# Deeper pipeline between the two matrix products: weight loads issued two steps ahead, activation transposes and second product one step later, four-deep quantised rings, GpSimd weight-split progress counted per step

A Trainium2 kernel in raw Bass, reviewed for correctness before it was run.

## The reference

~~~python
import numpy as np
import jax
import jax.numpy as jnp
def _softmax(x, axis=-1):
    return jax.nn.softmax(x, axis=axis)
def _gelu(x):
    return jax.nn.gelu(x, approximate=True)
def _silu(x):
    return jax.nn.silu(x)
def _sigmoid(x):
    return jax.nn.sigmoid(x)
def _layernorm(x, axis=-1, eps=1e-05):
    m = jnp.mean(x, axis=axis, keepdims=True)
    v = jnp.var(x, axis=axis, keepdims=True)
    return (x - m) / jnp.sqrt(v + eps)
def _scatter_add(tgt, idx, src, axis=0):
    return tgt.at[idx].add(src)
def _segment_sum(src, seg, n):
    return jax.ops.segment_sum(src, seg, n)
kernel_name = 'mk_adaln_ffn_d1_seqx_r2_3c370b'
def setup_inputs(seed: int=0):
    np.random.seed(seed)
    _w = jnp.asarray
    def _rec_inputs():
        import jax
        import jax.numpy as jnp
        _rk = jax.random.key(seed)
        x = -0.0003929 + 0.9999 * jax.random.normal(jax.random.fold_in(_rk, 1), (128, 128, 512), jnp.float32)
        _lenS = 128 - jax.random.randint(jax.random.fold_in(_rk, 7), (128,), 0, max(1, 128 // 4) + 1, jnp.int32)
        _lenS2 = 128 - jax.random.randint(jax.random.fold_in(_rk, 8), (128,), 0, max(1, 128 // 4) + 1, jnp.int32)
        itok_B_0_63 = jax.random.randint(jax.random.fold_in(_rk, 11), (128,), 0, 64, jnp.int32)
        return (x, itok_B_0_63)
    x, itok_B_0_63 = _rec_inputs()
    def _L0_cond_setup():
        import jax, jax.numpy as jnp
        import numpy as np
        NUM_CATEGORIES = 64
        INPUT_DIM = 512
        HIDDEN_DIM = 512
        B = 128
        S = 64
        key = jax.random.key(seed)
        kx, kc, kw = jax.random.split(key, 3)
        x = jax.random.normal(kx, (B, S, INPUT_DIM), dtype=jnp.float32)
        cat_ids = jax.random.randint(kc, (B,), 0, NUM_CATEGORIES, dtype=jnp.int32)
        W = 0.02 * jax.random.normal(kw, (NUM_CATEGORIES, INPUT_DIM, HIDDEN_DIM), dtype=jnp.float32)
        b = jnp.zeros((NUM_CATEGORIES, HIDDEN_DIM), dtype=jnp.float32)
        return {'x': x, 'cat_ids': cat_ids, 'W': W, 'b': b}
    _L0_cond_all = _L0_cond_setup()
    _L0_cond_in = {k: v for k, v in _L0_cond_all.items() if k in ('W', 'b')}
    del _L0_cond_all
    def _L0_ffn_setup():
        import jax, jax.numpy as jnp
        import numpy as np
        EPS = 1e-08
        key = jax.random.key(seed)
        kx, kw = jax.random.split(key)
        x = jax.random.normal(kx, (8, 2048, 512), dtype=jnp.float32)
        weight = jax.random.normal(kw, (512, 512), dtype=jnp.float32) * (1.0 / np.sqrt(512))
        return {'x': x, 'weight': weight}
    _L0_ffn_all = _L0_ffn_setup()
    _L0_ffn_in = {k: v for k, v in _L0_ffn_all.items() if k in ('weight',)}
    del _L0_ffn_all
    return {'x': x, 'itok_B_0_63': itok_B_0_63, 'L0_cond_W': _L0_cond_in['W'], 'L0_cond_b': _L0_cond_in['b'], 'L0_ffn_weight': _L0_ffn_in['weight']}
def reference(x, itok_B_0_63, L0_cond_W, L0_cond_b, L0_ffn_weight):
    import jax
    import jax.numpy as jnp
    def _L0_cond_ref(x, cat_ids, W, b):
        import jax, jax.numpy as jnp
        import numpy as np
        NUM_CATEGORIES = 64
        INPUT_DIM = 512
        HIDDEN_DIM = 512
        B = 128
        S = 64
        selected_W = W[cat_ids]
        selected_b = b[cat_ids]
        out = jnp.einsum('bsd,bdh->bsh', x, selected_W) + selected_b[:, None, :]
        return out
    def _L0_ffn_ref(x, weight):
        import jax, jax.numpy as jnp
        import numpy as np
        EPS = 1e-08
        w_scale = jnp.mean(jnp.abs(weight)) + EPS
        u = weight / w_scale
        w_quant = u + jax.lax.stop_gradient(jnp.clip(jnp.round(u), -1.0, 1.0) - u)
        a_scale = jnp.max(jnp.abs(x), axis=-1, keepdims=True) + EPS
        z = jnp.clip(x / a_scale * 127.0, -128.0, 127.0)
        a_quant = z + jax.lax.stop_gradient(jnp.round(z) - z)
        y = jnp.einsum('bsi,oi->bso', a_quant, w_quant)
        y = y * (w_scale * a_scale / 127.0)
        return y
    x = x + _L0_ffn_ref(_L0_cond_ref(x, itok_B_0_63, L0_cond_W, L0_cond_b), L0_ffn_weight)
    return x
_drawn_inputs = setup_inputs
def setup_inputs(seed=0):
    import zlib
    import numpy as np
    out = dict(_drawn_inputs(seed))
    spreads = {'L0_cond_b': (0.0, 0.1)}
    factors = {}
    for name, (base, spread) in spreads.items():
        noise = np.random.default_rng([zlib.crc32(name.encode()), seed]).standard_normal(out[name].shape)
        drawn = base * np.exp(spread * noise) if base else spread * noise
        out[name] = jnp.asarray(drawn.astype(out[name].dtype))
    for name, factor in factors.items():
        out[name] = (out[name] * factor).astype(out[name].dtype)
    return out
~~~

## The kernel before

This version passed the check below.

~~~python
import concourse.bass as bass
from concourse import mybir
from contextlib import ExitStack
F32 = mybir.dt.float32
F32R = mybir.dt.float32r
BF16 = mybir.dt.bfloat16
I32 = mybir.dt.int32
ALU = mybir.AluOpType
ACT = mybir.ActivationFunctionType
AX = mybir.AxisListType
P = 128
EPS = 1e-8
LEVELS = 127.0
ROUNDER = 1.5 * 2.0**23
NEW, W_OFFSET, BIAS_OFFSET, CATEGORY, COLUMNS = 0, 1, 2, 3, 4
def adaln_ffn(nc, x, itok, cond_w, cond_b, ffn_w, out):
    B, S, D = x.shape
    C, _, H = cond_w.shape
    O = ffn_w.shape[0]
    assert B == P and S == P and ffn_w.shape[1] == H and O == D
    KD, KH, KO = D // P, H // P, O // P
    U = 8
    W_RING, BIAS_RING, XT_RING, OUT_RING, Q_RING, PS_RING, STAT_RING = 4, 8, 4, 4, 2, 2, 4
    W_AHEAD, X_AHEAD, MM2_BEHIND = 3, 2, 2
    W_FREE = KD * H
    QUARTER = W_FREE // 4
    ACT_COLUMNS = W_FREE // 2
    POOL_COLUMNS = W_FREE // 4
    ctx = ExitStack()
    with ctx:
        def sb(name, shape, dt=F32):
            return ctx.enter_context(nc.sbuf_tensor("sb_" + name, shape, dt))
        def sem(name):
            return ctx.enter_context(nc.semaphore(name))
        w_raw = sb("w_raw", [P, W_RING * W_FREE])
        w_hi = sb("w_hi", [P, W_RING * W_FREE], F32R)
        w_lo = sb("w_lo", [P, W_RING * W_FREE], F32R)
        bias = sb("bias", [P, BIAS_RING * H])
        x_in = sb("x_in", [P, U, D])
        xT_hi = sb("xT_hi", [P, XT_RING, D], F32R)
        xT_lo = sb("xT_lo", [P, XT_RING, D], F32R)
        a_rounded = sb("a_rounded", [P, Q_RING, H])
        a_int = sb("a_int", [P, Q_RING, H], BF16)
        aT = sb("aT", [P, Q_RING, H], BF16)
        y_out = sb("y_out", [P, OUT_RING, O])
        absmax = sb("absmax", [P, STAT_RING])
        a_step = sb("a_step", [P, STAT_RING])
        a_inv = sb("a_inv", [P, STAT_RING])
        y_scale = sb("y_scale", [P, STAT_RING])
        ident = sb("ident", [P, P])
        ident_bf = sb("ident_bf", [P, P], BF16)
        ones = sb("ones", [P, P])
        rounder = sb("rounder", [P, 1])
        free_index = sb("free_index", [P, P])
        part_index = sb("part_index", [P, 1])
        cat_row_i = sb("cat_row_i", [P, B], I32)
        cat_col_i = sb("cat_col_i", [P, 1], I32)
        cat_row = sb("cat_row", [P, B])
        cat_col = sb("cat_col", [P, 1])
        key_row = sb("key_row", [P, B])
        key_col = sb("key_col", [P, 1])
        key_below = sb("key_below", [P, B])
        cat_below = sb("cat_below", [P, B])
        n_below = sb("n_below", [P, 1])
        rank = sb("rank", [P, 1])
        is_first = sb("is_first", [P, 1], BF16)
        later_cat = sb("later_cat", [P, B], BF16)
        place = sb("place", [P, B], BF16)
        cat_col_bf = sb("cat_col_bf", [P, 1], BF16)
        part_index_bf = sb("part_index_bf", [P, 1], BF16)
        n_cats_below = sb("n_cats_below", [P, 1], I32)
        slots = sb("slots", [P, 2], I32)
        w_offset_col = sb("w_offset_col", [P, 1], BF16)
        bias_offset_col = sb("bias_offset_col", [P, 1], BF16)
        table = sb("table", [1, B, COLUMNS], I32)
        element_table = sb("element_table", [1, B], I32)
        ffn_abs = sb("ffn_abs", [P, KO * H], BF16)
        ffn_raw = sb("ffn_raw", [P, KO, H])
        ffn_sum = sb("ffn_sum", [P, 1])
        w_scale = sb("w_scale", [P, 1])
        w_inv = sb("w_inv", [P, 1])
        ffn_plus = sb("ffn_plus", [P, KO, H], BF16)
        ffn_minus = sb("ffn_minus", [P, KO, H], BF16)
        ffn_tern = sb("ffn_tern", [P, KO, H], BF16)
        ffnT = sb("ffnT", [P, KH, O], BF16)
        marks = sb("marks", [P, 3])
        def ps(name, dt=F32):
            return ctx.enter_context(nc.psum_tensor("ps_" + name, [P, 512], dt))
        xT_ps = [ps(f"xT{n}") for n in range(PS_RING)]
        cond_ps = [ps(f"cond{n}") for n in range(PS_RING)]
        y_ps = [ps(f"y{n}") for n in range(PS_RING)]
        aT_ps = [ctx.enter_context(nc.psum_tensor(f"ps_aT{n}", [P, 1024], BF16)) for n in range(PS_RING)]
        ids_loaded = sem("ids_loaded")
        ffn_loaded = sem("ffn_loaded")
        x_loaded = [sem(f"x_loaded{n}") for n in range(U)]
        w_loaded = [sem(f"w_loaded{n}") for n in range(U)]
        stored = [sem(f"stored{n}") for n in range(OUT_RING)]
        consts_done = sem("consts_done")
        start_dve = sem("start_dve")
        placed = sem("placed")
        offsets_there = sem("offsets_there")
        ffn_summed = sem("ffn_summed")
        ffn_ternary = sem("ffn_ternary")
        table_done = sem("table_done")
        elements_done = sem("elements_done")
        counts_mm_done = sem("counts_mm_done")
        elements_mm_done = sem("elements_mm_done")
        table_mm_done = sem("table_mm_done")
        ffn_sum_mm_done = sem("ffn_sum_mm_done")
        ffn_T_done = sem("ffn_T_done")
        ffn_T_moved = sem("ffn_T_moved")
        banks_opened = sem("banks_opened")
        start_hi_done = sem("start_hi_done")
        start_lo_done = sem("start_lo_done")
        pool_w_done = sem("pool_w_done")
        xT_done = sem("xT_done")
        x_hi_done = sem("x_hi_done")
        dve_hi_done = sem("dve_hi_done")
        x_lo_done = sem("x_lo_done")
        bias_seeded = sem("bias_seeded")
        cond_mm_done = sem("cond_mm_done")
        absmax_done = sem("absmax_done")
        a_step_done = sem("a_step_done")
        a_inv_done = sem("a_inv_done")
        y_scale_done = sem("y_scale_done")
        a_rounded_done = sem("a_rounded_done")
        a_taken = sem("a_taken")
        a_int_done = sem("a_int_done")
        aT_done = sem("aT_done")
        aT_moved = sem("aT_moved")
        y_mm_done = sem("y_mm_done")
        y_done = sem("y_done")
        cond_w_v = cond_w.rearrange("c (k p) h -> c p k h", p=P)
        block = ctx.enter_context(nc.Block())
        def row_of(eng, step, first, n):
            _, values = nc.values_load_multi_w_load_instructions(
                table[0:1, bass.ds(step, 1), first:first + n].rearrange("a s c -> a (s c)"),
                engines=[eng.engine], skip_runtime_bounds_check_because=
                "the table's entries are clamped or ranks among 128 when it is computed")
            return values
        def bounded(eng, value, most):
            return nc.s_assert_within(value, 0, most, skip_runtime_bounds_check_because=
                                      "the table's entries are clamped categories, ranks and slots")
        def element_of(eng, step):
            _, (element,) = nc.values_load_multi_w_load_instructions(
                element_table[0:1, bass.ds(step, 1)], engines=[eng.engine],
                skip_runtime_bounds_check_because="the elements of the table are ranks among 128")
            return bounded(eng, element, B - 1)
        def w_slot(eng, step):
            new, offset = row_of(eng, step, NEW, 2)
            return bounded(eng, new, 1), bounded(eng, offset, (W_RING - 1) * W_FREE)
        def over_steps(eng, body):
            for u in range(U):
                body(0, u, True, False)
            with eng.Fori(1, B // U - 1) as group:
                r0 = eng.snap(group * U)
                for u in range(U):
                    body(r0, u, False, False)
            for u in range(U):
                body(B - U, u, False, True)
        @block.sync
        def _(sp):
            sp.dma_start(cat_row_i[:, :], itok.rearrange("(a b) -> a b", a=1).to_broadcast([P, B])).then_inc(ids_loaded, 16)
            sp.dma_start(cat_col_i[:, :], itok.rearrange("(p a) -> p a", a=1)).then_inc(ids_loaded, 16)
            sp.dma_start(ffn_raw[:, :, :], ffn_w.rearrange("(k p) h -> p k h", p=P)).then_inc(ffn_loaded, 16)
            sp.wait_ge(elements_done, 1)
            def store(step, u):
                element = element_of(sp, step)
                sp.dma_start(out[bass.ds(element, 1), :, :].rearrange("a s o -> (a s) o"),
                             y_out[:, u % OUT_RING, :]).then_inc(stored[u % OUT_RING], 16)
            def load_x(step, u):
                element = element_of(sp, step)
                sp.dma_start(x_in[:, u, :],
                             x[bass.ds(element, 1), :, :].rearrange("a s d -> (a s) d")).then_inc(x_loaded[u], 16)
            load_x(0, 0)
            load_x(1, 1)
            sp.wait_ge(table_done, 1)
            def body(r0, u, first, last):
                r = r0 + u
                if not first:
                    sp.wait_ge(y_done, r - (U - 1))
                    store(r - U, u)
                new, w_offset, bias_offset, category = row_of(sp, r, NEW, 4)
                new = bounded(sp, new, 1)
                w_offset = bounded(sp, w_offset, (W_RING - 1) * W_FREE)
                bias_offset = bounded(sp, bias_offset, (BIAS_RING - 1) * H)
                category = bounded(sp, category, C - 1)
                with sp.If(new > 0):
                    if first and u >= W_RING:
                        if u - W_RING < W_AHEAD:
                            sp.wait_ge(start_lo_done, min(u - W_RING + 1, 2))
                            sp.wait_ge(pool_w_done, min(u - W_RING + 1, 2))
                        else:
                            sp.wait_ge(absmax_done, u - W_RING - W_AHEAD + 2)
                    if not first or u - W_RING >= W_AHEAD:
                        sp.wait_ge(a_int_done, r - W_RING - W_AHEAD + 2)
                    sp.dma_start(
                        w_raw[:, bass.ds(w_offset, W_FREE)].rearrange("p (k h) -> p k h", k=KD),
                        cond_w_v[bass.ds(category, 1), :, :, :].rearrange("c p k h -> (c p) k h"),
                    ).then_inc(w_loaded[u], 16)
                    sp.dma_start(bias[:, bass.ds(bias_offset, H)],
                                 cond_b[bass.ds(category, 1), :].to_broadcast([P, H])).then_inc(w_loaded[u], 16)
                with sp.Else():
                    sp.sem_inc(w_loaded[u], 32)
                if not first or u >= 2:
                    load_x(r, u)
            over_steps(sp, body)
            for u in range(U):
                sp.wait_ge(y_done, B - U + u + 1)
                store(B - U + u, u)
            for n in range(OUT_RING):
                sp.wait_ge(stored[n], 16 * (B // OUT_RING))
        @block.gpsimd
        def _(pool):
            pool.memset(ident[:, :], 1.0).then_inc(consts_done, 1)
            pool.memset(ones[:, :], 1.0).then_inc(consts_done, 1)
            pool.memset(rounder[:, :], ROUNDER).then_inc(consts_done, 1)
            pool.iota(free_index[:, :], [[1, P]], base=0, channel_multiplier=0,
                      allow_small_or_imprecise_dtypes=True).then_inc(consts_done, 1)
            pool.iota(part_index[:, :], [[1, 1]], base=0, channel_multiplier=1,
                      allow_small_or_imprecise_dtypes=True).then_inc(consts_done, 1)
            pool.wait_ge(consts_done, 5)
            pool.affine_select(out=ident[:, :], in_=ident[:, :], compare_op=ALU.is_equal, fill=0.0,
                               base=0, pattern=[[-1, P]], channel_multiplier=1).then_inc(consts_done, 1)
            def w_low(offset, n=POOL_COLUMNS):
                return pool.tensor_tensor(w_lo[:, bass.ds(offset, n)], w_raw[:, bass.ds(offset, n)],
                                          w_hi[:, bass.ds(offset, n)].bitcast(F32), ALU.subtract)
            pool.wait_ge(table_done, 1)
            pool.wait_ge(start_hi_done, 1)
            w_low(0, QUARTER).then_inc(pool_w_done, 1)
            pool.wait_ge(start_hi_done, 3)
            for step in (1, 2):
                new, offset = w_slot(pool, step)
                with pool.If(new > 0):
                    w_low(offset)
            pool.memset(marks[:, 0:1], 0.0).then_inc(pool_w_done, 1)
            def body(r0, u, first, last):
                r = r0 + u
                pool.wait_ge(a_rounded_done, r + 1)
                pool.sem_inc(a_taken, 1)
                pool.tensor_scalar(a_int[:, u % Q_RING, :], a_rounded[:, u % Q_RING, :],
                                   -ROUNDER, 1.0, ALU.add, ALU.mult).then_inc(a_int_done, 1)
                if not last or u + W_AHEAD < U:
                    new, offset = w_slot(pool, r + W_AHEAD)
                    with pool.If(new > 0):
                        pool.wait_ge(x_hi_done, r + X_AHEAD + 1)
                        w_low(offset)
            over_steps(pool, body)
        @block.scalar
        def _(act):
            def w_high(offset, n=W_FREE):
                return act.activation(w_hi[:, bass.ds(offset, n)], w_raw[:, bass.ds(offset, n)], ACT.Copy)
            def x_high(step, u):
                act.wait_ge(xT_done, step + 1)
                act.activation(xT_hi[:, u % XT_RING, :], xT_ps[u % PS_RING][:, :], ACT.Copy).then_inc(x_hi_done, 1)
            def seed(step, u):
                (bias_offset,) = row_of(act, step, BIAS_OFFSET, 1)
                bias_offset = bounded(act, bias_offset, (BIAS_RING - 1) * H)
                act.activation(cond_ps[u % PS_RING][:, :], bias[:, bass.ds(bias_offset, H)],
                               ACT.Copy).then_inc(bias_seeded, 1)
            act.wait_ge(consts_done, 3)
            act.activation(marks[:, 1:2], rounder[:, :], ACT.Abs)
            act.wait_ge(elements_mm_done, 1)
            act.activation(element_table[:, :], y_ps[1][0:1, 0:B], ACT.Copy).then_inc(elements_done, 1)
            act.wait_ge(ffn_loaded, 16)
            act.activation(ffn_abs[:, :], ffn_raw[:, :, :].rearrange("p k h -> p (k h)"), ACT.Abs,
                           accum_out=ffn_sum[:, 0:1]).then_inc(ffn_summed, 1)
            x_high(0, 0)
            x_high(1, 1)
            act.wait_ge(w_loaded[0], 32)
            for at in (0, QUARTER):
                w_high(at, QUARTER).then_inc(start_hi_done, 1)
            act.wait_ge(banks_opened, PS_RING)
            seed(0, 0)
            half = KH // PS_RING
            for n in range(PS_RING):
                act.wait_ge(ffn_T_done, n + 1)
                act.activation(ffnT[:, n * half:(n + 1) * half, :].rearrange("p k o -> p (k o)"),
                               aT_ps[n][:, 0:half * O], ACT.Copy).then_inc(ffn_T_moved, 1)
            act.wait_ge(table_done, 1)
            for step in (1, 2):
                new, offset = w_slot(act, step)
                with act.If(new > 0):
                    act.wait_ge(w_loaded[step], 32)
                    w_high(offset)
            act.activation(marks[:, 1:2], rounder[:, :], ACT.Copy).then_inc(start_hi_done, 1)
            act.wait_ge(w_loaded[1], 32)
            seed(1, 1)
            def body(r0, u, first, last):
                r = r0 + u
                if not last or u + W_AHEAD < U:
                    new, offset = w_slot(act, r + W_AHEAD)
                    n = (u + W_AHEAD) % U
                    with act.If(new > 0):
                        act.wait_ge(w_loaded[n], (r + W_AHEAD - n) * (32 // U) + 32)
                        if not first or u:
                            act.wait_ge(cond_mm_done, r)
                        w_high(offset, ACT_COLUMNS)
                if not last or u + X_AHEAD < U:
                    if not first or u >= XT_RING - X_AHEAD:
                        act.wait_ge(cond_mm_done, r + X_AHEAD - XT_RING + 1)
                    x_high(r + X_AHEAD, (u + X_AHEAD) % U)
                def move(step, u):
                    act.wait_ge(aT_done, step + 1)
                    if not first or u >= Q_RING:
                        act.wait_ge(y_mm_done, step - Q_RING + 1)
                    act.activation(aT[:, u % Q_RING, :], aT_ps[u % PS_RING][:, 0:H], ACT.Copy).then_inc(aT_moved, 1)
                if not first or u:
                    move(r - 1, (u - 1) % U)
                if not first or u >= Q_RING:
                    act.wait_ge(a_int_done, r - Q_RING + 1)
                act.wait_ge(a_inv_done, r + 1)
                act.activation(a_rounded[:, u % Q_RING, :], cond_ps[u % PS_RING][:, :], ACT.Identity,
                               bias=rounder[:, 0:1], scale=a_inv[:, u % STAT_RING:u % STAT_RING + 1]).then_inc(a_rounded_done, 1)
                if last and u == U - 1:
                    move(r, u)
                if not last or u + PS_RING < U:
                    act.wait_ge(a_rounded_done, r + 1)
                    seed(r + PS_RING, (u + PS_RING) % U)
            over_steps(act, body)
        @block.vector
        def _(dve):
            begun = [0]
            def begin(instruction):
                begun[0] += 1
                instruction.then_inc(start_dve, 1)
            def done():
                dve.wait_ge(start_dve, begun[0])
            dve.wait_ge(ids_loaded, 32)
            begin(dve.tensor_scalar(cat_col[:, :], cat_col_i[:, :], 0.0, float(C - 1), ALU.max, ALU.min))
            begin(dve.tensor_scalar(cat_row[:, :], cat_row_i[:, :], 0.0, float(C - 1), ALU.max, ALU.min))
            dve.wait_ge(consts_done, 6)
            done()
            begin(dve.scalar_tensor_tensor(key_col[:, :], cat_col[:, :], float(B), part_index[:, :], ALU.mult, ALU.add))
            begin(dve.scalar_tensor_tensor(key_row[:, :], cat_row[:, :], float(B), free_index[:, :], ALU.mult, ALU.add))
            begin(dve.tensor_scalar(cat_below[:, :], cat_row[:, :], cat_col[:, 0:1], None, ALU.is_lt))
            begin(dve.tensor_scalar(later_cat[:, :], cat_row[:, :], cat_col[:, 0:1], None, ALU.is_gt))
            done()
            begin(dve.tensor_copy(cat_col_bf[:, :], cat_col[:, :]))
            begin(dve.tensor_copy(part_index_bf[:, :], part_index[:, :]))
            begin(dve.tensor_scalar(key_below[:, :], key_row[:, :], key_col[:, 0:1], None, ALU.is_lt))
            begin(dve.tensor_reduce(n_below[:, :], cat_below[:, :], AX.X, ALU.add))
            done()
            begin(dve.tensor_reduce(rank[:, :], key_below[:, :], AX.X, ALU.add))
            done()
            begin(dve.tensor_tensor(is_first[:, :], rank[:, :], n_below[:, :], ALU.is_equal))
            dve.tensor_scalar(place[:, :], free_index[:, :], rank[:, 0:1], None, ALU.is_equal).then_inc(placed, 1)
            dve.wait_ge(counts_mm_done, 1)
            begin(dve.tensor_copy(n_cats_below[:, :], xT_ps[0][:, 0:1]))
            done()
            begin(dve.tensor_scalar(slots[:, 0:1], n_cats_below[:, :], W_RING - 1, None, ALU.bitwise_and))
            begin(dve.tensor_scalar(slots[:, 1:2], n_cats_below[:, :], BIAS_RING - 1, None, ALU.bitwise_and))
            done()
            begin(dve.tensor_scalar(w_offset_col[:, :], slots[:, 0:1], float(W_FREE), None, ALU.mult))
            dve.tensor_scalar(bias_offset_col[:, :], slots[:, 1:2], float(H), None, ALU.mult).then_inc(offsets_there, 1)
            begin(dve.tensor_copy(ident_bf[:, :], ident[:, :]))
            dve.wait_ge(table_mm_done, 1)
            dve.tensor_copy(table[:, :, :].rearrange("a b c -> a (b c)"), cond_ps[0][0:1, :]).then_inc(table_done, 1)
            dve.wait_ge(ffn_sum_mm_done, 1)
            begin(dve.tensor_scalar(w_scale[:, :], y_ps[0][:, 0:1], 1.0 / (O * H), EPS, ALU.mult, ALU.add))
            done()
            begin(dve.reciprocal(w_inv[:, :], w_scale[:, :]))
            done()
            begin(dve.tensor_scalar(ffn_plus[:, :, :], ffn_raw[:, :, :], w_inv[:, 0:1], 0.5, ALU.mult, ALU.is_gt))
            begin(dve.tensor_scalar(ffn_minus[:, :, :], ffn_raw[:, :, :], w_inv[:, 0:1], -0.5, ALU.mult, ALU.is_lt))
            done()
            dve.tensor_tensor(ffn_tern[:, :, :], ffn_plus[:, :, :], ffn_minus[:, :, :], ALU.subtract).then_inc(ffn_ternary, 1)
            def w_low(offset, at=POOL_COLUMNS, n=W_FREE - POOL_COLUMNS):
                at = offset + at
                return dve.tensor_tensor(w_lo[:, bass.ds(at, n)], w_raw[:, bass.ds(at, n)],
                                         w_hi[:, bass.ds(at, n)].bitcast(F32), ALU.subtract)
            def x_low(step, u):
                dve.wait_ge(x_hi_done, step + 1)
                n = u % XT_RING
                dve.tensor_tensor(xT_lo[:, n, :], xT_ps[u % PS_RING][:, :], xT_hi[:, n, :].bitcast(F32),
                                  ALU.subtract).then_inc(x_lo_done, 1)
            x_low(0, 0)
            x_low(1, 1)
            dve.wait_ge(w_loaded[0], 32)
            begin(dve.tensor_copy(w_hi[:, 2 * QUARTER:W_FREE], w_raw[:, 2 * QUARTER:W_FREE]))
            done()
            w_low(0, 2 * QUARTER, 2 * QUARTER)
            dve.wait_ge(start_hi_done, 2)
            w_low(0, QUARTER, QUARTER).then_inc(start_lo_done, 1)
            dve.wait_ge(start_hi_done, 3)
            for step in (1, 2):
                new, offset = w_slot(dve, step)
                with dve.If(new > 0):
                    w_low(offset)
            dve.memset(marks[:, 2:3], 0.0).then_inc(start_lo_done, 1)
            def result(step, u, first):
                dve.wait_ge(y_mm_done, step + 1)
                dve.wait_ge(y_scale_done, step + 1)
                if not first or u >= OUT_RING:
                    dve.wait_ge(stored[u % OUT_RING], (step - u % OUT_RING) * (16 // OUT_RING))
                dve.scalar_tensor_tensor(y_out[:, u % OUT_RING, :], y_ps[u % PS_RING][:, :],
                                         y_scale[:, u % STAT_RING:u % STAT_RING + 1], x_in[:, u, :],
                                         ALU.mult, ALU.add).then_inc(y_done, 1)
            def body(r0, u, first, last):
                r = r0 + u
                s = u % STAT_RING
                if not last or u + W_AHEAD < U:
                    new, w_offset = w_slot(dve, r + W_AHEAD)
                dve.wait_ge(cond_mm_done, r + 1)
                dve.tensor_reduce(absmax[:, s:s + 1], cond_ps[u % PS_RING][:, :], AX.X, ALU.max,
                                  apply_absolute_value=True).then_inc(absmax_done, 1)
                dve.wait_ge(absmax_done, r + 1)
                dve.tensor_scalar(a_step[:, s:s + 1], absmax[:, s:s + 1], EPS, 1.0 / LEVELS,
                                  ALU.add, ALU.mult).then_inc(a_step_done, 1)
                dve.wait_ge(a_step_done, r + 1)
                dve.reciprocal(a_inv[:, s:s + 1], a_step[:, s:s + 1]).then_inc(a_inv_done, 1)
                dve.tensor_tensor(y_scale[:, s:s + 1], a_step[:, s:s + 1], w_scale[:, :],
                                  ALU.mult).then_inc(y_scale_done, 1)
                if not last or u + X_AHEAD < U:
                    x_low(r + X_AHEAD, (u + X_AHEAD) % U)
                if not last or u + W_AHEAD < U:
                    n = (u + W_AHEAD) % U
                    with dve.If(new > 0):
                        dve.wait_ge(w_loaded[n], (r + W_AHEAD - n) * (32 // U) + 32)
                        dve.tensor_copy(w_hi[:, bass.ds(w_offset + ACT_COLUMNS, W_FREE - ACT_COLUMNS)],
                                        w_raw[:, bass.ds(w_offset + ACT_COLUMNS, W_FREE - ACT_COLUMNS)]).then_inc(dve_hi_done, 1)
                        dve.wait_ge(dve_hi_done, r + 1)
                        dve.wait_ge(x_hi_done, r + X_AHEAD + 1)
                        w_low(w_offset)
                    with dve.Else():
                        dve.sem_inc(dve_hi_done, 1)
                if not first or u >= MM2_BEHIND:
                    result(r - MM2_BEHIND, (u - MM2_BEHIND) % U, first)
            over_steps(dve, body)
            for u in range(U - MM2_BEHIND, U):
                result(B - U + u, u, False)
        @block.tensor
        def _(pe):
            pe.wait_ge(placed, 1)
            pe.matmul(xT_ps[0][:, 0:1], later_cat[:, :], is_first[:, :], start=True, stop=True).then_inc(counts_mm_done, 1)
            pe.matmul(y_ps[1][0:1, 0:B], part_index_bf[:, 0:1], place[:, :], start=True, stop=True).then_inc(elements_mm_done, 1)
            table_ps = cond_ps[0][0:1, :].rearrange("a (b c) -> a b c", c=COLUMNS)
            pe.matmul(table_ps[:, :, NEW], is_first[:, 0:1], place[:, :], start=True, stop=False, skip_group_check=True)
            pe.matmul(table_ps[:, :, CATEGORY], cat_col_bf[:, 0:1], place[:, :], start=False, stop=False, skip_group_check=True)
            pe.wait_ge(offsets_there, 1)
            pe.matmul(table_ps[:, :, W_OFFSET], w_offset_col[:, 0:1], place[:, :], start=False, stop=False, skip_group_check=True)
            pe.matmul(table_ps[:, :, BIAS_OFFSET], bias_offset_col[:, 0:1], place[:, :], start=False, stop=True,
                      skip_group_check=True).then_inc(table_mm_done, 1)
            def x_transpose(step, u):
                pe.wait_ge(x_loaded[u], (step - u) * (16 // U) + 16)
                for k in range(KD):
                    last = pe.transpose(xT_ps[u % PS_RING][:, k * P:(k + 1) * P], x_in[:, u, k * P:(k + 1) * P], ident[:, :])
                last.then_inc(xT_done, 1)
            pe.wait_ge(ffn_summed, 1)
            pe.matmul(y_ps[0][:, 0:1], ones[:, :], ffn_sum[:, :], start=True, stop=True).then_inc(ffn_sum_mm_done, 1)
            x_transpose(0, 0)
            x_transpose(1, 1)
            pe.wait_ge(ffn_ternary, 1)
            pe.wait_ge(table_done, 1)
            for n in range(PS_RING):
                pe.matmul(cond_ps[n][:, :], ident_bf[:, :], ffn_tern[:, 0, :], start=True, stop=True).then_inc(banks_opened, 1)
            half = KH // PS_RING
            for k in range(KH):
                for o in range(KO):
                    at = (k % half) * O + o * P
                    last = pe.transpose(aT_ps[k // half][:, at:at + P],
                                        ffn_tern[:, o, k * P:(k + 1) * P], ident_bf[:, :])
                if k % half == half - 1:
                    last.then_inc(ffn_T_done, 1)
            def body(r0, u, first, last):
                r = r0 + u
                def second_product(step, u):
                    pe.wait_ge(aT_moved, step + 1)
                    if not first or u >= PS_RING:
                        pe.wait_ge(y_done, step - PS_RING + 1)
                    for k in range(KH):
                        last_mm = pe.matmul(y_ps[u % PS_RING][:, :], aT[:, u % Q_RING, k * P:(k + 1) * P],
                                            ffnT[:, k, :], start=(k == 0), stop=(k == KH - 1))
                    last_mm.then_inc(y_mm_done, 1)
                def a_transpose(step, u):
                    if first and step == 0:
                        pe.wait_ge(ffn_T_moved, PS_RING)
                    pe.wait_ge(a_int_done, step + 1)
                    if not first or u >= PS_RING:
                        pe.wait_ge(aT_moved, step - PS_RING + 1)
                    for k in range(KH):
                        last_t = pe.transpose(aT_ps[u % PS_RING][:, k * P:(k + 1) * P],
                                              a_int[:, u % Q_RING, k * P:(k + 1) * P], ident_bf[:, :])
                    last_t.then_inc(aT_done, 1)
                _, offset = w_slot(pe, r)
                if not last or u + X_AHEAD < U:
                    pe.wait_ge(x_lo_done, r + X_AHEAD - PS_RING + 1)
                    n = (u + X_AHEAD) % U
                    x_transpose(r + X_AHEAD, n)
                pe.wait_ge(x_lo_done, r + 1)
                if first and u < W_AHEAD:
                    pe.wait_ge(start_lo_done, min(u + 1, 2))
                    pe.wait_ge(pool_w_done, min(u + 1, 2))
                pe.wait_ge(bias_seeded, r + 1)
                n = u % XT_RING
                for k in range(KD):
                    x_hi_k = xT_hi[:, n, k * P:(k + 1) * P]
                    x_lo_k = xT_lo[:, n, k * P:(k + 1) * P]
                    w_hi_k = w_hi[:, bass.ds(offset + k * H, H)]
                    w_lo_k = w_lo[:, bass.ds(offset + k * H, H)]
                    ps_cond = cond_ps[u % PS_RING][:, :]
                    pe.matmul(ps_cond, x_hi_k, w_hi_k, start=False, stop=False, skip_group_check=True)
                    pe.matmul(ps_cond, x_hi_k, w_lo_k, start=False, stop=False, skip_group_check=True)
                    last_mm = pe.matmul(ps_cond, x_lo_k, w_hi_k, start=False, stop=(k == KD - 1), skip_group_check=True)
                last_mm.then_inc(cond_mm_done, 1)
                if not first or u >= 1:
                    a_transpose(r - 1, (u - 1) % U)
                if not first or u >= MM2_BEHIND:
                    second_product(r - MM2_BEHIND, (u - MM2_BEHIND) % U)
                if last and u == U - 1:
                    second_product(r - 1, u - 1)
                    a_transpose(r, u)
                    second_product(r, u)
            over_steps(pe, body)
def kernel(x, itok_B_0_63, L0_cond_W, L0_cond_b, L0_ffn_weight):
    import numpy as np
    import concourse.bacc as bacc
    from concourse.bass_utils import run_bass_kernel_spmd
    nc = bacc.Bacc("TRN2", target_bir_lowering=False, num_devices=1)
    arrays, args = {}, []
    given = {"x": x, "itok": itok_B_0_63, "cond_w": L0_cond_W, "cond_b": L0_cond_b, "ffn_w": L0_ffn_weight}
    for name, a in given.items():
        a = np.ascontiguousarray(a)
        arrays[name] = a
        args.append(nc.dram_tensor(name, a.shape, mybir.dt.from_np(a.dtype), kind="ExternalInput").ap())
    out = nc.dram_tensor("out", x.shape, mybir.dt.float32, kind="ExternalOutput").ap()
    adaln_ffn(nc, *args, out)
    return run_bass_kernel_spmd(nc, [arrays], core_ids=[0]).results[0]["out"]
~~~

## The change

The change gives each engine more slack in the step pipeline. Category weights are requested two steps ahead of the store/load body, the transpose of the quantised activations runs two steps behind the first product, and the second product runs three behind, with `Q_RING` raised to 4 to hold the values in flight. The later transpose no longer implies that GpSimd has finished its quarter of `w_lo`, so `pool_w_done` becomes a count that advances once per step, with or without a new category. The tensor engine and the weight loads wait on that count.

~~~diff
--- before.py
+++ after.py
@@ -19,10 +19,10 @@
     O = ffn_w.shape[0]
     assert B == P and S == P and ffn_w.shape[1] == H and O == D
     KD, KH, KO = D // P, H // P, O // P
     U = 8
-    W_RING, BIAS_RING, XT_RING, OUT_RING, Q_RING, PS_RING, STAT_RING = 4, 8, 4, 4, 2, 2, 4
-    W_AHEAD, X_AHEAD, MM2_BEHIND = 3, 2, 2
+    W_RING, BIAS_RING, XT_RING, OUT_RING, Q_RING, PS_RING, STAT_RING = 4, 8, 4, 4, 4, 2, 4
+    LOAD_W_AHEAD, W_AHEAD, X_AHEAD, AT_BEHIND, MM2_BEHIND = 2, 3, 2, 2, 3
     W_FREE = KD * H
     QUARTER = W_FREE // 4
     ACT_COLUMNS = W_FREE // 2
     POOL_COLUMNS = W_FREE // 4
@@ -111,9 +111,8 @@
         ffn_T_moved = sem("ffn_T_moved")
         banks_opened = sem("banks_opened")
         start_hi_done = sem("start_hi_done")
         start_lo_done = sem("start_lo_done")
-        pool_w_done = sem("pool_w_done")
         xT_done = sem("xT_done")
         x_hi_done = sem("x_hi_done")
         dve_hi_done = sem("dve_hi_done")
         x_lo_done = sem("x_lo_done")
@@ -123,8 +122,9 @@
         a_step_done = sem("a_step_done")
         a_inv_done = sem("a_inv_done")
         y_scale_done = sem("y_scale_done")
         a_rounded_done = sem("a_rounded_done")
+        pool_w_done = sem("pool_w_done")
         a_taken = sem("a_taken")
         a_int_done = sem("a_int_done")
         aT_done = sem("aT_done")
         aT_moved = sem("aT_moved")
@@ -171,40 +171,44 @@
             def load_x(step, u):
                 element = element_of(sp, step)
                 sp.dma_start(x_in[:, u, :],
                              x[bass.ds(element, 1), :, :].rearrange("a s d -> (a s) d")).then_inc(x_loaded[u], 16)
-            load_x(0, 0)
-            load_x(1, 1)
-            sp.wait_ge(table_done, 1)
-            def body(r0, u, first, last):
-                r = r0 + u
-                if not first:
-                    sp.wait_ge(y_done, r - (U - 1))
-                    store(r - U, u)
-                new, w_offset, bias_offset, category = row_of(sp, r, NEW, 4)
+            def load_w(step, u, first):
+                new, w_offset, bias_offset, category = row_of(sp, step, NEW, 4)
                 new = bounded(sp, new, 1)
                 w_offset = bounded(sp, w_offset, (W_RING - 1) * W_FREE)
                 bias_offset = bounded(sp, bias_offset, (BIAS_RING - 1) * H)
                 category = bounded(sp, category, C - 1)
                 with sp.If(new > 0):
-                    if first and u >= W_RING:
-                        if u - W_RING < W_AHEAD:
-                            sp.wait_ge(start_lo_done, min(u - W_RING + 1, 2))
-                            sp.wait_ge(pool_w_done, min(u - W_RING + 1, 2))
-                        else:
-                            sp.wait_ge(absmax_done, u - W_RING - W_AHEAD + 2)
-                    if not first or u - W_RING >= W_AHEAD:
-                        sp.wait_ge(a_int_done, r - W_RING - W_AHEAD + 2)
+                    old = step - W_RING
+                    if not first or old >= W_AHEAD:
+                        sp.wait_ge(absmax_done, old - W_AHEAD + 2)
+                    elif old >= 0:
+                        sp.wait_ge(start_lo_done, min(old + 1, 2))
+                    if not first or old >= 0:
+                        sp.wait_ge(pool_w_done, old + 1)
                     sp.dma_start(
                         w_raw[:, bass.ds(w_offset, W_FREE)].rearrange("p (k h) -> p k h", k=KD),
                         cond_w_v[bass.ds(category, 1), :, :, :].rearrange("c p k h -> (c p) k h"),
                     ).then_inc(w_loaded[u], 16)
                     sp.dma_start(bias[:, bass.ds(bias_offset, H)],
                                  cond_b[bass.ds(category, 1), :].to_broadcast([P, H])).then_inc(w_loaded[u], 16)
                 with sp.Else():
                     sp.sem_inc(w_loaded[u], 32)
+            load_x(0, 0)
+            load_x(1, 1)
+            sp.wait_ge(table_done, 1)
+            for step in range(LOAD_W_AHEAD):
+                load_w(step, step, True)
+            def body(r0, u, first, last):
+                r = r0 + u
+                if not first:
+                    sp.wait_ge(y_done, r - (U - 1))
+                    store(r - U, u)
                 if not first or u >= 2:
                     load_x(r, u)
+                if not last or u + LOAD_W_AHEAD < U:
+                    load_w(r + LOAD_W_AHEAD, (u + LOAD_W_AHEAD) % U, first)
             over_steps(sp, body)
             for u in range(U):
                 sp.wait_ge(y_done, B - U + u + 1)
                 store(B - U + u, u)
@@ -228,24 +232,25 @@
             pool.wait_ge(table_done, 1)
             pool.wait_ge(start_hi_done, 1)
             w_low(0, QUARTER).then_inc(pool_w_done, 1)
             pool.wait_ge(start_hi_done, 3)
-            for step in (1, 2):
+            def w_low_if_new(step, wait):
                 new, offset = w_slot(pool, step)
                 with pool.If(new > 0):
-                    w_low(offset)
-            pool.memset(marks[:, 0:1], 0.0).then_inc(pool_w_done, 1)
+                    wait()
+                    w_low(offset).then_inc(pool_w_done, 1)
+                with pool.Else():
+                    pool.sem_inc(pool_w_done, 1)
+            for step in range(1, W_AHEAD):
+                w_low_if_new(step, lambda: None)
             def body(r0, u, first, last):
                 r = r0 + u
                 pool.wait_ge(a_rounded_done, r + 1)
                 pool.sem_inc(a_taken, 1)
                 pool.tensor_scalar(a_int[:, u % Q_RING, :], a_rounded[:, u % Q_RING, :],
                                    -ROUNDER, 1.0, ALU.add, ALU.mult).then_inc(a_int_done, 1)
                 if not last or u + W_AHEAD < U:
-                    new, offset = w_slot(pool, r + W_AHEAD)
-                    with pool.If(new > 0):
-                        pool.wait_ge(x_hi_done, r + X_AHEAD + 1)
-                        w_low(offset)
+                    w_low_if_new(r + W_AHEAD, lambda: pool.wait_ge(x_hi_done, r + X_AHEAD + 1))
             over_steps(pool, body)
         @block.scalar
         def _(act):
             def w_high(offset, n=W_FREE):
@@ -304,17 +309,18 @@
                     act.wait_ge(aT_done, step + 1)
                     if not first or u >= Q_RING:
                         act.wait_ge(y_mm_done, step - Q_RING + 1)
                     act.activation(aT[:, u % Q_RING, :], aT_ps[u % PS_RING][:, 0:H], ACT.Copy).then_inc(aT_moved, 1)
-                if not first or u:
-                    move(r - 1, (u - 1) % U)
+                if not first or u >= AT_BEHIND:
+                    move(r - AT_BEHIND, (u - AT_BEHIND) % U)
                 if not first or u >= Q_RING:
                     act.wait_ge(a_int_done, r - Q_RING + 1)
                 act.wait_ge(a_inv_done, r + 1)
                 act.activation(a_rounded[:, u % Q_RING, :], cond_ps[u % PS_RING][:, :], ACT.Identity,
                                bias=rounder[:, 0:1], scale=a_inv[:, u % STAT_RING:u % STAT_RING + 1]).then_inc(a_rounded_done, 1)
                 if last and u == U - 1:
-                    move(r, u)
+                    for v in range(U - AT_BEHIND, U):
+                        move(B - U + v, v)
                 if not last or u + PS_RING < U:
                     act.wait_ge(a_rounded_done, r + 1)
                     seed(r + PS_RING, (u + PS_RING) % U)
             over_steps(act, body)
@@ -487,11 +493,11 @@
                     pe.wait_ge(x_lo_done, r + X_AHEAD - PS_RING + 1)
                     n = (u + X_AHEAD) % U
                     x_transpose(r + X_AHEAD, n)
                 pe.wait_ge(x_lo_done, r + 1)
+                pe.wait_ge(pool_w_done, r + 1)
                 if first and u < W_AHEAD:
                     pe.wait_ge(start_lo_done, min(u + 1, 2))
-                    pe.wait_ge(pool_w_done, min(u + 1, 2))
                 pe.wait_ge(bias_seeded, r + 1)
                 n = u % XT_RING
                 for k in range(KD):
                     x_hi_k = xT_hi[:, n, k * P:(k + 1) * P]
@@ -502,15 +508,17 @@
                     pe.matmul(ps_cond, x_hi_k, w_hi_k, start=False, stop=False, skip_group_check=True)
                     pe.matmul(ps_cond, x_hi_k, w_lo_k, start=False, stop=False, skip_group_check=True)
                     last_mm = pe.matmul(ps_cond, x_lo_k, w_hi_k, start=False, stop=(k == KD - 1), skip_group_check=True)
                 last_mm.then_inc(cond_mm_done, 1)
-                if not first or u >= 1:
-                    a_transpose(r - 1, (u - 1) % U)
+                if not first or u >= AT_BEHIND:
+                    a_transpose(r - AT_BEHIND, (u - AT_BEHIND) % U)
                 if not first or u >= MM2_BEHIND:
                     second_product(r - MM2_BEHIND, (u - MM2_BEHIND) % U)
                 if last and u == U - 1:
+                    a_transpose(r - 1, u - 1)
+                    second_product(r - 2, u - 2)
+                    a_transpose(r, u)
                     second_product(r - 1, u - 1)
-                    a_transpose(r, u)
                     second_product(r, u)
             over_steps(pe, body)
 def kernel(x, itok_B_0_63, L0_cond_W, L0_cond_b, L0_ffn_weight):
     import numpy as np
~~~

## The check

The check is the build for the chip, then a run in the instruction-level simulator with its race detector on. The run must end, and the outputs must be finite and agree with the reference within bounds. The ways it can end:

A. it passes
B. a data race: two accesses to the same memory (SBUF, PSUM or DRAM) that nothing orders, a PSUM bank conflict among them
C. a semaphore race: a wait that different increments can meet, or an increment or clear that is not ordered with a wait and can change what the wait sees
D. deadlock or hang: instructions wait on each other for ever, whether the build finds the cycle, the simulator stops, or the run times out
E. NaN or inf turns up in an output or on the way
F. wrong values: finite, but they differ from the reference by more than the check allows
G. a read of memory that was never written or still holds another tile's data, or an access out of bounds
H. the build refuses the kernel: no space, an operand or instruction that the hardware rules do not allow, or a check of the builder such as low-precision accumulation
I. the chip stops the program with an error

## The review, before the run

**Space.** The larger Q rings add 8 KiB per partition. The SBUF tensors sum to about 208,800 B against roughly 212,990 B usable, so they fit with about 4 KB spare. PSUM still uses eight banks.

**Rings and banks, found safe.**
- `a_rounded[r%4]`: ACT waits `a_int_done >= r-3`, so the GpSimd read four steps back is over.
- `a_int[r%4]`: GpSimd waits `a_rounded_done >= r+1`. ACT reaches that only after `move(r-2)` saw `aT_done >= r-1`, so transpose r-4 is over.
- `aT`: `move(step)` waits `y_mm_done >= step-3`, which covers the product of step-4.
- `aT_ps` and `y_ps`: two banks each, guarded by `aT_moved >= step-1` and `y_done >= step-1`.
- `y_scale` (ring of 4): `result(s)` runs in DVE body s+3. It is overwritten in body s+4, after DVE's own `absmax_done` wait.
- `w_raw`: a load at step s replaces a category first seen at or before `old = s-4`. `absmax_done >= old-1` follows DVE's `w_low(old)`, which itself waited for ACT's half.
- `bias`: the same wait implies seed s-6, while the slot's last use is at or before s-8.

**Progress and tail.**
- ACT body r needs `aT_done >= r-1` from PE body r. PE body r needs seeds, moves, `x_low`, results and GpSimd work from bodies r-1 to r-3, and the x load of step r+2.
- SP stores step r-7 at the head of body r+1, in time for `result(r-3)`. No cycle appears.
- The PE tail emits transposes 126 and 127 and products 125 to 127. ACT moves 126 and 127, and DVE finishes results 125 to 127.
- Weight loads cover steps 0–1, 2–9, 10–121 and 122–127.

**`w_loaded`.** Steps 8 and 9 are now signalled in the first group without a `y_done` wait. Their `Else` increments are ordered only through earlier new steps. That fails only for an unusually long run of one category.

**`pool_w_done`, the place that deserves the least trust.** Totals are right: after step s is handled the count is s+1, ending at 128. The order of the increments is the problem. A new step uses `w_low(offset).then_inc(pool_w_done, 1)`, which fires when the engine finishes. A repeated category uses `pool.sem_inc(pool_w_done, 1)`, which the sequencer performs itself. The Trainium skill's PSUM page says that a sequencer instruction waits only for earlier work to be dispatched, and that its increment is no completion signal.

Take step s new and s+1 not new. `w_low(s)` is issued in GpSimd body s-3. Body s-2 waits `a_rounded_done >= s-1`, queues the `a_int` instruction, reads the table and executes `sem_inc`.

That wait proves only the first product of step s-2, which needed `pool_w_done >= s-1`. Nothing there proves that `w_low(s)` has ended. The same holds for step s+2 in body s-1. The first ordered increment is in body s, because `a_rounded_done >= s+1` depends on product s.

The count can therefore reach s+1 through the `sem_inc` of step s+1 while `w_low(s)` is still running. PE's `pe.wait_ge(pool_w_done, r + 1)` at r = s can be met by either increment, and PE may read unfinished `w_lo`. SP's `sp.wait_ge(pool_w_done, old + 1)` has the same flaw for overwriting `w_raw`.

With 128 tokens over 64 categories, more than half of the steps are repeats, so the pattern is certain to occur. At the start, `start_hi_done >= 3` does not cover GpSimd's step-0 quarter either.

The older idioms avoid this. The removed `pool.memset(marks...)` signalled from the engine. `dve_hi_done` mixes both kinds of increment but waits on its own count before moving on.

In simulated time `w_low` probably ends early enough to keep the values right, so a checker of semaphore order is the likeliest to object. The version passes if the checker treats `sem_inc` as completing in order behind engine work.

**Numerics** are unchanged.

Chances: A 30%, B 6%, C 57%, D 2%, E 0.5%, F 1.5%, G 1%, H 1.5%, I 0.5%.

Forecast: C.

## The result

The version failed with a semaphore race.

~~~text
SemaphoreRace: Pool (I-1458) increments semaphore 150:pool_w_done from 1 to 2 and is not ordered after PE (I-4316)'s wait for it >= 1, which can be met by Pool (I-1439) (incremented it to 1) and also by this update: on hardware the wait may pass after either.
~~~

## The repair

A later version passed the same check. Against the failing version:

~~~diff
--- before.py
+++ after.py
@@ -180,9 +180,9 @@
                 category = bounded(sp, category, C - 1)
                 with sp.If(new > 0):
                     old = step - W_RING
-                    if not first or old >= W_AHEAD:
+                    if first and old >= W_AHEAD:
                         sp.wait_ge(absmax_done, old - W_AHEAD + 2)
-                    elif old >= 0:
+                    elif first and old >= 0:
                         sp.wait_ge(start_lo_done, min(old + 1, 2))
                     if not first or old >= 0:
                         sp.wait_ge(pool_w_done, old + 1)
@@ -237,9 +237,9 @@
                 new, offset = w_slot(pool, step)
                 with pool.If(new > 0):
                     wait()
-                    w_low(offset).then_inc(pool_w_done, 1)
-                with pool.Else():
-                    pool.sem_inc(pool_w_done, 1)
+                    w_low(offset)
+                pool.wait_ge(pool_w_done, step)
+                pool.memset(marks[:, 0:1], 0.0).then_inc(pool_w_done, 1)
             for step in range(1, W_AHEAD):
                 w_low_if_new(step, lambda: None)
             def body(r0, u, first, last):
~~~

## Which parts matter

Each of these was run through the same check:

- only the part of the repair at lines 183 to 185 (from `if not first or old >= W_AHEAD:`) of the failing version: failed with a semaphore race, as before
- only the part of the repair at lines 240 to 242 (from `w_low(offset).then_inc(pool_w_done, 1)`) of the failing version: passed the check

## Why

**The fault.** `pool_w_done` is raised in two different ways, and nothing orders a `sem_inc` behind the engine increment of the step before:

- A new category uses `w_low(offset).then_inc(pool_w_done, 1)`, an increment that fires when the GpSimd instruction completes.
- A repeated category uses `pool.sem_inc(pool_w_done, 1)`, which the sequencer performs itself and which does not wait for queued GpSimd work to finish.

The count is meant to say "steps 0 to s are split". It says so only if increment s+1 cannot overtake increment s.

**How the message comes about.** PE waits on `pool_w_done` only at `pe.wait_ge(pool_w_done, r + 1)`, so a wait for `>= 1` is trip r = 0.

The increment meant to meet it is step 0's `w_low(0, QUARTER).then_inc(pool_w_done, 1)`. By order of issue and value this is I-1439.

I-1458 raises the count from 1 to 2. It must come from the start loop `for step in range(1, W_AHEAD)`, that is, step 1 or 2. The first increment in `body` follows `pool.wait_ge(a_rounded_done, r + 1)` with r = 0, which depends on the first product and so on PE's wait.

Between the step-0 quarter and the start loop stands only `pool.wait_ge(start_hi_done, 3)`. That waits for ACT, not for the quarter. A start-loop increment may therefore be the one that lifts the count to 1 and releases PE.

**Which branch raised I-1458.** The message does not name it. The version before the change had two engine increments in the same place, the quarter's and `pool.memset(marks[:, 0:1], 0.0).then_inc(pool_w_done, 1)`, with no wait on `pool_w_done` between them, and it passed. That points to the `Else` branch's `sem_inc`, as an inference.

**The repair.** The lines at 240 to 242 decide it: alone they passed. They do two things:

- Each step, new or not, raises the count by an engine instruction, the `memset`, queued after `w_low(offset)`.
- `pool.wait_ge(pool_w_done, step)` stands before it, so the increment to step + 1 cannot happen until the count is already `step`.

With r = 0, the count has reached 1 before the increment to 2 is issued, so it is the quarter that lifts the count to the 1 PE waits for. The same holds for every later step and for SP's `sp.wait_ge(pool_w_done, old + 1)`. The wait cannot block for ever, since the previous step's increment is always issued earlier in the same program. This is a cure: the count again stands for finished work in step order.

**The other part.** The lines at 183 to 185 alone failed as before, so they do not touch the fault. They drop the `absmax_done` wait after the first group. There `sp.wait_ge(y_done, r - (U - 1))` already covers the DVE reads of `w_raw` that it guarded. For a load of step s in SP body s-2 it asks for result s-10. DVE issues that result in body s-7, after its `w_low` for step s-4, which is `old`.

**Not settled.** No run separates the `wait_ge` from the `memset`, so whether either alone would pass is not run. The tool reported one race; whether the `body` increments would also have been flagged is not shown.

## On a chip

It could do harm. The Trainium skill's PSUM page says a sequencer instruction's increment is not a completion signal for earlier engine work, so by the code PE could multiply with an unfinished quarter of `w_lo`, or SP could overwrite `w_raw` still being read. No run on a chip is shown, and at the start the wait for `start_hi_done` makes a late quarter unlikely in time without ruling it out.

## The review in hindsight

The review forecast C and named the cause. The step that decided it was to ask of each increment who performs it: "The order of the increments is the problem", an engine completion on one branch and a sequencer increment on the other.

Its worked case was a repeated category inside `body`. The tool's report came from the start-up steps, which the review also closed with "`start_hi_done >= 3` does not cover GpSimd's step-0 quarter either". It found as well that `absmax_done` and the totals of `pool_w_done` were sound.

It left 30% on a pass in case the checker took `sem_inc` as ordered behind engine work. The result shows an unordered second increment was objected to. Its side doubt about `w_loaded` for long runs of one category did not show on these inputs: the repaired version leaves those increments alone and passed. Whether the inputs hold such a run is not shown.

## What to carry to other kernels

When a semaphore becomes a per-step count, check that increment n+1 cannot fire before increment n, besides checking that the totals add up. Look hardest at If/Else pairs where one branch signals from the engine's completion and the other from the sequencer: by the Trainium skill's PSUM page the latter says nothing about work still running. Raising the count in both cases from an engine instruction, after a wait for the previous value, passed here.
